# A change to a kernel

A Trainium2 kernel in Tile for eight cores. Each change is traced through the code before it is run; then its result is given, and at the end why.

## The reference

~~~python
import numpy as np
import jax
import jax.numpy as jnp
def _softmax(x, axis=-1):
    return jax.nn.softmax(x, axis=axis)
def _gelu(x):
    return jax.nn.gelu(x, approximate=True)
def _silu(x):
    return jax.nn.silu(x)
def _sigmoid(x):
    return jax.nn.sigmoid(x)
def _layernorm(x, axis=-1, eps=1e-05):
    m = jnp.mean(x, axis=axis, keepdims=True)
    v = jnp.var(x, axis=axis, keepdims=True)
    return (x - m) / jnp.sqrt(v + eps)
def _scatter_add(tgt, idx, src, axis=0):
    return tgt.at[idx].add(src)
def _segment_sum(src, seg, n):
    return jax.ops.segment_sum(src, seg, n)
kernel_name = 'mk_seq_preln_d1_jaxref_r4_1837bf'
def setup_float32(seed: int=0):
    np.random.seed(seed)
    _w = jnp.asarray
    def _L0_attn_setup():
        import jax, jax.numpy as jnp
        import numpy as np
        MAX_WAVELENGTH = 10000.0
        NEG_INF = -1000000000.0
        def apply_rope(x):
            S, D = (x.shape[1], x.shape[-1])
            inv_freq = 1.0 / MAX_WAVELENGTH ** (jnp.arange(0, D, 2, dtype=jnp.float32) / D)
            t = jnp.arange(S, dtype=jnp.float32)[:, None] * inv_freq[None, :]
            emb = jnp.concatenate([t, t], axis=-1)
            cos = jnp.cos(emb)[None, :, None, :].astype(x.dtype)
            sin = jnp.sin(emb)[None, :, None, :].astype(x.dtype)
            x1, x2 = jnp.split(x, 2, axis=-1)
            rotated = jnp.concatenate([-x2, x1], axis=-1)
            return x * cos + rotated * sin
        key = jax.random.key(0)
        k1, k2, k3 = jax.random.split(key, 3)
        B, S, dim = (2, 512, 256)
        x = jax.random.normal(k1, (B, S, dim), dtype=jnp.float32)
        w_qkv = jax.random.normal(k2, (dim, 3 * dim), dtype=jnp.float32) * dim ** (-0.5)
        w_proj = jax.random.normal(k3, (dim, dim), dtype=jnp.float32) * dim ** (-0.5)
        b_proj = jnp.zeros((dim,), dtype=jnp.float32)
        return {'x': x, 'w_qkv': w_qkv, 'w_proj': w_proj, 'b_proj': b_proj}
    _L0_attn_in = _L0_attn_setup()
    def _L0_ffn_setup():
        import jax, jax.numpy as jnp
        import numpy as np
        INPUT_SIZE = 256
        OUTPUT_SIZE = 256
        key = jax.random.key(0)
        kx, kt, kp, ktn, kpn = jax.random.split(key, 5)
        x = jax.random.normal(kx, (8, 512, INPUT_SIZE), dtype=jnp.float32)
        theta = jax.random.normal(kt, (INPUT_SIZE, OUTPUT_SIZE), dtype=jnp.float32) * 0.02
        phi = jax.random.normal(kp, (INPUT_SIZE, OUTPUT_SIZE), dtype=jnp.float32) * 0.02
        theta_noise = jax.random.normal(ktn, (INPUT_SIZE, OUTPUT_SIZE), dtype=jnp.float32) * 0.01
        phi_noise = jax.random.normal(kpn, (INPUT_SIZE, OUTPUT_SIZE), dtype=jnp.float32) * 0.01
        return {'x': x, 'theta': theta, 'phi': phi, 'theta_noise': theta_noise, 'phi_noise': phi_noise}
    _L0_ffn_in = _L0_ffn_setup()
    _d = {'L0_attn_x': _L0_attn_in['x'], 'L0_attn_w_qkv': _L0_attn_in['w_qkv'], 'L0_attn_w_proj': _L0_attn_in['w_proj'], 'L0_attn_b_proj': _L0_attn_in['b_proj'], 'L0_ffn_theta': _L0_ffn_in['theta'], 'L0_ffn_phi': _L0_ffn_in['phi'], 'L0_ffn_theta_noise': _L0_ffn_in['theta_noise'], 'L0_ffn_phi_noise': _L0_ffn_in['phi_noise']}
    _x0 = _d['L0_attn_x']
    _d['L0_attn_x'] = jax.random.normal(jax.random.fold_in(jax.random.key(0), 1), (4, 2048, 256), dtype=_x0.dtype)
    del _x0
    return _d
def reference_float32(L0_attn_x, L0_attn_w_qkv, L0_attn_w_proj, L0_attn_b_proj, L0_ffn_theta, L0_ffn_phi, L0_ffn_theta_noise, L0_ffn_phi_noise):
    def _L0_attn_ref(x, w_qkv, w_proj, b_proj):
        import jax, jax.numpy as jnp
        import numpy as np
        MAX_WAVELENGTH = 10000.0
        NEG_INF = -1000000000.0
        def apply_rope(x):
            S, D = (x.shape[1], x.shape[-1])
            inv_freq = 1.0 / MAX_WAVELENGTH ** (jnp.arange(0, D, 2, dtype=jnp.float32) / D)
            t = jnp.arange(S, dtype=jnp.float32)[:, None] * inv_freq[None, :]
            emb = jnp.concatenate([t, t], axis=-1)
            cos = jnp.cos(emb)[None, :, None, :].astype(x.dtype)
            sin = jnp.sin(emb)[None, :, None, :].astype(x.dtype)
            x1, x2 = jnp.split(x, 2, axis=-1)
            rotated = jnp.concatenate([-x2, x1], axis=-1)
            return x * cos + rotated * sin
        B, S, dim = x.shape
        heads = 16
        head_dim = dim // heads
        scale = head_dim ** (-0.5)
        qkv = x @ w_qkv
        qkv = qkv.reshape(B, S, 3, heads, head_dim)
        Q, K, V = (qkv[:, :, 0], qkv[:, :, 1], qkv[:, :, 2])
        Q = apply_rope(Q)
        K = apply_rope(K)
        attn = jnp.einsum('bqhd,bkhd->bhqk', Q, K) * scale
        causal = jnp.tril(jnp.ones((S, S), dtype=bool))[None, None]
        attn = jnp.where(causal, attn, jnp.asarray(NEG_INF, attn.dtype))
        attn = jax.nn.softmax(attn, axis=-1)
        out = jnp.einsum('bhqk,bkhd->bqhd', attn, V).reshape(B, S, dim)
        return out @ w_proj + b_proj
    def _L0_ffn_ref(x, theta, phi, theta_noise, phi_noise):
        import jax, jax.numpy as jnp
        import numpy as np
        INPUT_SIZE = 256
        OUTPUT_SIZE = 256
        real = jnp.einsum('bti,io->bto', x, jnp.cos(theta + theta_noise))
        imag = jnp.einsum('bti,io->bto', x, jnp.sin(phi + phi_noise))
        return jnp.sqrt(real * real + imag * imag)
    x = L0_attn_x
    x = x + _L0_attn_ref(_layernorm(x, axis=-1), L0_attn_w_qkv, L0_attn_w_proj, L0_attn_b_proj)
    x = x + _L0_ffn_ref(_layernorm(x, axis=-1), L0_ffn_theta, L0_ffn_phi, L0_ffn_theta_noise, L0_ffn_phi_noise)
    return x
_drawn_inputs = setup_float32
def setup_float32(seed=0):
    import zlib
    import numpy as np
    out = dict(_drawn_inputs(seed))
    spreads = {'L0_attn_b_proj': (0.0, 0.1)}
    factors = {'L0_ffn_theta': 8.0, 'L0_ffn_theta_noise': 8.0}
    for name, (base, spread) in spreads.items():
        noise = np.random.default_rng([zlib.crc32(name.encode()), seed]).standard_normal(out[name].shape)
        drawn = base * np.exp(spread * noise) if base else spread * noise
        out[name] = jnp.asarray(drawn.astype(out[name].dtype))
    for name, factor in factors.items():
        out[name] = (out[name] * factor).astype(out[name].dtype)
    return out
def setup_inputs():
    return {k: jnp.asarray(v).astype(jnp.bfloat16) for k, v in setup_float32(0).items()}
def reference(**inputs):
    out = reference_float32(**{k: v.astype(jnp.float32) for k, v in inputs.items()})
    return jax.tree.map(lambda v: v.astype(jnp.bfloat16), out)
~~~

## The kernel

This version passes the check below. Parts that the changes do not touch are left out, as marked.

~~~python
from contextlib import ExitStack
import numpy as np
import concourse.bass as bass
from concourse import mybir
from concourse.replica_groups import get_cc_xor_peer_info
FP32 = mybir.dt.float32
BF16 = mybir.dt.bfloat16
I32 = mybir.dt.int32
ACT = mybir.ActivationFunctionType
ALU = mybir.AluOpType
ENG = mybir.EngineType
S = 2048
D = 256
H = 16
HD = 16
NCH = 4
TWO_PI = 6.283185307179586
SUM_LO = 1e-20
SUM_HI = 1e20
def input_shard_spec():
    return {"L0_attn_x": (("core_a", "core_b"), None, None)}
def _tables():
# ... lines 23 to 26 left out
    ext = np.tile(np.concatenate([np.cos(ang), np.sin(ang)], 0), (4, 1)).astype(bf)
# ... lines 28 to 36 left out
    bc = np.zeros((128, 4, 128))
# ... lines 38 to 41 left out
    sel = np.zeros((128, 128))
# ... lines 43 to 47 left out
def kernel(tc, ins, outs):
# ... lines 49 to 69 left out
    ):
        stack.enter_context(tc.manual_schedule(engines={ENG.Activation, ENG.PE, ENG.DVE, ENG.Pool}))
        xs = [cst.tile([128, 4, D], BF16, name=f"xs{c}") for c in range(NCH)]
        rope = [cst.tile([128, 512], BF16, name=f"rope{c}") for c in range(NCH)]
        ropeq = [cst.tile([128, 256], BF16, name=f"ropeq{c}") for c in range(NCH)]
        early_sb = cst.tile([128, 256], BF16, name="early_sb")
        late_sb = cst.tile([128, 1152], BF16, name="late_sb")
        ident, ssum = early_sb[:, 0:128], early_sb[:, 128:256]
        gat = lambda g: late_sb[:, g * 128 : g * 128 + 128]
        bcm = lambda g: late_sb[:, 512 + g * 128 : 640 + g * 128]
        sel = late_sb[:, 1024:1152]
        mask = cst.tile([128, 64], BF16, name="mask")
        mask2 = cst.tile([128, 2, 512], BF16, name="mask2")
        w_sb = cst.tile([128, 2, 3 * D], BF16, name="w_sb")
        wp_sb = cst.tile([128, 4, D], BF16, name="wp_sb")
        b_sb = cst.tile([1, D], BF16, name="b_sb")
        onec = cst.tile([128, 1], BF16, name="onec")
        nc.vector.memset(onec[:], 1.0)
        ones = cst.tile([1, 128], BF16, name="ones")
        nc.vector.memset(ones[:], 1.0)
        th = cst.tile([128, 4, 2, D], BF16, name="th")
        xown = cst.tile([128, 8, D], BF16, name="xown")
        zero = cst.tile([128, 512], BF16, name="zero")
        nc.vector.memset(zero[:], 0.0)
        mhalf = cst.tile([128, 4], FP32, name="mhalf")
# ... lines 95 to 97 left out
        def load_x(c, n=1):
            w = 4 // n
            for i in range(n):
                nc.sync.dma_start(
                    out=xs[c][:, i * w : i * w + w, :], in_=xv[:, 4 * c + i * w : 4 * c + i * w + w, :]
                )
        def load_rope(c):
            nc.sync.dma_start(out=rope[c][:], in_=rope_d[:, c * 512 : c * 512 + 512])
            nc.sync.dma_start(
                out=ropeq[c][:],
                in_=own_d[bass.ds(par, 1), :, c * 256 : c * 256 + 256].rearrange("q p n -> (q p) n"),
            )
        def load_x0(eng, i):
            eng.dma_start(out=xs[0][:, 2 * i : 2 * i + 2, :], in_=xv[:, 2 * i : 2 * i + 2, :])
        load_x0(nc.sync, 0)
# ... lines 113 to 132 left out
        warm = sps.tile([128, 2, 512], FP32, name="s")
        for i in range(10):
            nc.tensor.matmul(warm[:, i % 2, :], lhsT=zero[:, 0:128], rhs=zero[:], start=True, stop=True)
        wext = cst.tile([128, 2, 32, 32], BF16, name="wext")
        def expand_w():
            for kt in range(2):
                wv = w_sb[:, kt, 0:512].rearrange("p (h d) -> p h d", d=16)
                nc.vector.tensor_copy(wext[:, kt, :, 0:16], wv)
                nc.vector.tensor_copy(wext[:, kt, :, 24:32], wv[:, :, 0:8])
                nc.vector.tensor_scalar(wext[:, kt, :, 16:24], wv[:, :, 8:16], -1.0, None, ALU.mult)
        def wx(kind, kt, g):
            return wext[:, kt, 16 * kind + 4 * g : 16 * kind + 4 * g + 4, :].rearrange("p h d -> p (h d)")
        cs = cst.tile([128, 2, 2, D], BF16, name="cs")
        tf = wk.tile([128, 2, 512], FP32, name="tf", bufs=1)
        tn = wk.tile([128, 2, 512], I32, name="tn", bufs=1)
        half = wk.tile([128, 512], FP32, name="half", bufs=1)
        ang = {}
        def angle_sum():
            ang["ps"] = ps = sps.tile([128, 2, 512], FP32, name="s")
            for k in range(2):
                for j in range(2):
                    nc.tensor.matmul(
                        ps[:, k, :],
                        lhsT=ident,
                        rhs=th[:, 2 * k + j, :, :].rearrange("p a n -> p (a n)"),
                        start=j == 0,
                        stop=j == 1,
                    )
        def angle_round(k):
            nc.scalar.activation(tn[:, k], ang["ps"][:, k, :], ACT.Copy, scale=1.0 / TWO_PI)
        def angle_wrap(k):
            nc.vector.scalar_tensor_tensor(tf[:, k], tn[:, k], -TWO_PI, ang["ps"][:, k, :], ALU.mult, ALU.add)
        def angle_sin():
            nc.scalar.activation(half[:], tf[:, 0], ACT.Sin, scale=0.5)
            nc.scalar.activation(cs[:, :, 1, :], tf[:, 1].rearrange("p (a n) -> p a n", a=2), ACT.Sin)
        def angle_cos():
            h2 = half[:].rearrange("p (a n) -> p a n", a=2)
            nc.vector.scalar_tensor_tensor(cs[:, :, 0, :], h2, 2.0, h2, ALU.mult, ALU.mult)
        def load_late_weights():
            nc.gpsimd.memset(wp_sb[:], 0.0)
            for h in range(4):
                nc.gpsimd.dma_start(
                    out=wp_sb[32 * h : 32 * h + 16, :, :],
                    in_=wproj.rearrange("(g h d) n -> h d g n", g=4, h=4)[h],
                )
            nc.gpsimd.dma_start(out=b_sb[:], in_=bproj.rearrange("(o n) -> o n", o=1))
        xnT = [cst.tile([128, 2, 512], BF16, name=f"xnT{c}") for c in range(NCH)]
        kx = [cst.tile([128, 4, 512], BF16, name=f"kx{c}") for c in range(NCH)]
        qx = [cst.tile([128, 4, 256], BF16, name=f"qx{c}") for c in range(NCH)]
        vx = [cst.tile([128, 4, H, 32], BF16, name=f"vx{c}") for c in range(NCH)]
        rbuf = cst.tile([128, 4, 8, 2, D], BF16, name="rbuf")
        def ln_stats(src, n, tag):
            st = wk.tile([128, n, 6], FP32, name=f"st{tag}")
            mv = wk.tile([128, n, 2], FP32, name=f"mv{tag}")
            for i in range(n):
                nc.vector.bn_stats(st[:, i, :], src(i))
            for i in range(n):
                nc.vector.bn_aggr(mv[:, i, :], st[:, i, :])
            rs = wk.tile([128, n], FP32, name=f"rs{tag}")
            nc.gpsimd.tensor_scalar(rs[:], mv[:, :, 1], 1e-5, None, ALU.add)
            nc.gpsimd.tensor_tensor(rs[:], rs[:], mhalf[:, 0:n], ALU.pow)
            return mv, rs
        def sbank(dt=FP32):
            return sps.tile([128, 2, 512] if dt == FP32 else [128, 2, 1024], dt, name="s")
        turn = [0]
        def bank(early, dt=FP32):
            turn[0] += 1
            if early and turn[0] % 2:
                return sbank(dt)[:, 0, :]
            return bgps.tile([128, 512] if dt == FP32 else [128, 1024], dt, name="bg")[:]
        def prep_tasks(c, early):
            xn = wk.tile([128, 4, D], BF16, name="xn")
            qe = wk.tile([128, 4, 256], BF16, name="qe")
            sv = {}
            def stats():
                sv["s"] = ln_stats(lambda i: xs[c][:, i, :], 4, "a")
            def apply():
                mv, rs = sv["s"]
                for i in range(4):
                    eng = nc.vector if c == 0 or (c == 1 and i < 2) else nc.gpsimd
                    eng.tensor_scalar(
                        xn[:, i, :], xs[c][:, i, :], mv[:, i, 0:1], rs[:, i : i + 1], ALU.subtract, ALU.mult
                    )
            def vinit():
                nc.gpsimd.memset(vx[c][:, :, :, 17:32], 0.0)
                nc.gpsimd.memset(vx[c][:, :, :, 16:17], 1.0)
            def tr():
                tp = bank(early, BF16).rearrange("p (a t n) -> p a t n", a=2, t=4)
                for dt in range(2):
                    for t in range(4):
                        nc.tensor.transpose(tp[:, dt, t, :], xn[:, t, dt * 128 : dt * 128 + 128], ident)
                nc.vector.tensor_copy(xnT[c][:].rearrange("p a n -> p (a n)"), tp.rearrange("p a t n -> p (a t n)"))
            def k(g):
                kp = bank(early)
                for dt in range(2):
                    nc.tensor.matmul(kp, lhsT=wx(1, dt, g), rhs=xnT[c][:, dt, :], start=dt == 0, stop=dt == 1)
                nc.vector.tensor_mul(kx[c][:, g, :], kp, rope[c][:])
# ... lines 230 to 245 left out
            def q2(gp):
# ... lines 247 to 257 left out
                else:
                    nc.vector.tensor_copy(dst, qs)
            def v(tp):
                vp = bank(early)
                for t in range(2):
# ... lines 263 to 274 left out
        ob = {}
        on = {}
        acc2 = accps.tile([128, 2, 256], FP32, name="acc")
        def attn_steps(c, g):
# ... lines 279 to 287 left out
            if g == 0:
                ob[c] = wk.tile([128, 4, 256], BF16, name="ob")
            for step in steps:
                width = step[-1][2] + step[-1][1]
                pts = []
                def score(hp, step=step, width=width, pts=pts):
                    if True:
# ... lines 295 to 306 left out
                        pt = ptp.tile([128, 2, 512], BF16, name="pt")
                        nc.scalar.activation(pt[:, :, 0:width], sp[:, :, 0:width], ACT.Exp, scale=0.25)
                        pts.append(pt)
                def maskit(step=step, pts=pts):
                    for pt in pts:
                        if step[0][0] == 4 * c:
                            p2 = pt[:].rearrange("p h (s n) -> p h s n", s=2)[:, :, :, 0:64]
                            nc.vector.tensor_tensor(
                                p2, p2, mask[:].unsqueeze(1).unsqueeze(1).broadcast_to([128, 2, 2, 64]), ALU.mult
                            )
                            p1 = pt[:, :, 448:512]
                            nc.vector.tensor_tensor(p1, p1, mask[:].unsqueeze(1).broadcast_to([128, 2, 64]), ALU.mult)
                        elif step[0][0] == 4 * c + 2:
                            p1 = pt[:, :, 0:64]
                            meng.tensor_tensor(p1, p1, mask[:].unsqueeze(1).broadcast_to([128, 2, 64]), ALU.mult)
                def value(step=step, pts=pts, seen=seen):
                    acc = acc2[:, g % 2, :]
                    for i, (kb, w, col) in enumerate(step):
                        for h in range(4):
                            nc.tensor.matmul(
                                acc[32 * h : 32 * h + 32, 256 - w : 256],
                                lhsT=vx[kb // 4][:, kb % 4, 4 * g + h, :],
# ... lines 329 to 331 left out
                                tile_position=(0, 32 * h),
                                skip_group_check=True,
                            )
                    if seen + len(step) == nseg:
                        if c == NCH - 1 and g == 3:
                            for t in range(2):
                                nc.vector.tensor_copy(
                                    ob[c][:, g, t * 128 : t * 128 + 128], acc[:, t * 128 : t * 128 + 128]
                                )
                        else:
                            nc.vector.tensor_copy(ob[c][:, g, :], acc)
                res.append((score, maskit, value))
                seen += len(step)
            return res
        okay = cst.tile([128, 256], BF16, name="okay")
        nc.gpsimd.memset(okay[:], 1.0)
        def check_sums(rec):
            n = rec.shape[0]
            ok = okay[0:n, :]
            for lim, op in ((1.0 / SUM_HI, ALU.is_ge), (1.0 / SUM_LO, ALU.is_le)):
                eq = wk.tile([128, 256], BF16, name="eq")
                nc.gpsimd.tensor_scalar(eq[0:n, :], rec, lim, None, op)
                nc.gpsimd.tensor_tensor(ok, ok, eq[0:n, :], ALU.mult)
        flag = cst.tile([1, 16], I32, name="flag")
        nc.gpsimd.memset(flag[:], 0)
        flags = cst.tile([1, 8, 16], I32, name="flags")
        nc.gpsimd.memset(flags[:], 0)
        idle = cst.tile([1, 16], BF16, name="idle")
        idles = cst.tile([1, 8, 16], BF16, name="idles")
        nc.gpsimd.memset(idles[:], 0.0)
        anyflag = cst.tile([1, 1], I32, name="anyflag")
        us = {}
        def unsafe_min():
            us["red"] = red = wk.tile([128, 1], BF16, name="red")
            nc.vector.tensor_reduce(red[:], okay[:], mybir.AxisListType.X, ALU.min)
        def unsafe_count():
            us["cnt"] = cnt = bank(False)[0:1, 0:1]
            nc.tensor.matmul(cnt, lhsT=us["red"][:], rhs=onec[:], start=True, stop=True)
        def unsafe_flag():
            nc.vector.tensor_scalar(flag[:, 0:1], us["cnt"], 127.5, None, ALU.is_lt)
        def share_flag():
            cc = col["cc"]
            cc.remote_dma_broadcast_einops(flags[:], flag[:], remote_sem=cc.sems[-1], repeat="R p f -> S p R f")
            cc.wait_inc(cc.sems[-1], 16, acquire=[flags[:]])
        def any_flag():
            nc.vector.tensor_reduce(anyflag[:], flags[:, :, 0], mybir.AxisListType.X, ALU.max)
        def redo(c, t):
            acc = wk.tile([128, 4, 128], BF16, name="redo_o", bufs=1)
            sc = wk.tile([128, 2048], FP32, name="redo_s", bufs=1)
            pr = wk.tile([128, 2048], BF16, name="tn", bufs=1)
            neg = wk.tile([128, 512], FP32, name="half", bufs=1)
            nk = 512 * c + 512
            nc.vector.tensor_scalar(neg[:], mask2[:, t, :], -1.0, 1e30, ALU.add, ALU.mult)
            for g in range(4):
                for h in range(4):
                    r0 = 32 * h
                    for j in range(c + 1):
                        sp = bank(False)
                        nc.tensor.matmul(
                            sp,
                            lhsT=qx[c][r0 : r0 + 32, g, t * 128 : t * 128 + 128],
                            rhs=kx[j][r0 : r0 + 32, g, :],
                            start=True,
                            stop=True,
                            tile_position=(r0, 0),
                        )
                        dst = sc[:, j * 512 : j * 512 + 512]
                        if j < c:
                            nc.vector.tensor_copy(dst, sp)
                        else:
                            nc.vector.tensor_mul(dst, sp, mask2[:, t, :])
                            nc.vector.tensor_add(dst, dst, neg[:])
                    mx = wk.tile([128, 1], FP32, name="redo_x")
                    nc.vector.tensor_reduce(mx[:], sc[:, 0:nk], mybir.AxisListType.X, ALU.max)
                    nc.vector.tensor_scalar(mx[:], mx[:], -0.25, None, ALU.mult)
                    ls = wk.tile([128, 1], FP32, name="redo_l")
                    nc.scalar.activation(
                        pr[:, 0:nk], sc[:, 0:nk], ACT.Exp, bias=mx[:, 0:1], scale=0.25, accum_out=ls[:]
                    )
                    nc.vector.reciprocal(ls[:], ls[:])
                    nc.vector.tensor_scalar(pr[:, 0:nk], pr[:, 0:nk], ls[:, 0:1], None, ALU.mult)
                    op = bank(False)
                    for j in range(c + 1):
                        tp = sbank(BF16)[:, 0, 0:512]
                        for b in range(4):
                            col = j * 512 + b * 128
                            nc.tensor.transpose(tp[:, b * 128 : b * 128 + 128], pr[:, col : col + 128], ident)
                        pT = wk.tile([128, 512], BF16, name="redo_t")
                        nc.vector.tensor_copy(pT[:], tp)
                        for b in range(4):
                            nc.tensor.matmul(
                                op[r0 : r0 + 32, 0:128],
                                lhsT=vx[j][:, b, 4 * g + h, :],
                                rhs=pT[:, b * 128 : b * 128 + 128],
                                start=j == 0 and b == 0,
                                stop=j == c and b == 3,
                                tile_position=(0, r0),
                            )
                    nc.vector.tensor_copy(acc[r0 : r0 + 32, g, :], op[r0 : r0 + 32, 0:128])
            again = finish(c, t, acc)
            for k in ("proj", "center", "flip", "ffn", "total", "root", "close"):
                again[k]()
        def fallback():
            val = nc.values_load(anyflag[0:1, 0:1], min_val=0, max_val=1)
            with tc.If(val != 0, preferred_fallthrough_block=False):
                cc = col["cc"]
                nc.gpsimd.memset(rbuf[0:1].rearrange("p b t q d -> p (b t q) d")[:, :, 0:1], 0.0)
                nc.gpsimd.tensor_copy(idle[:], rbuf[0:1, 0, 0, 0, 0:16])
                cc.remote_dma_broadcast_einops(idles[:], idle[:], remote_sem=cc.sems[4], repeat="R p f -> S p R f")
                cc.wait_inc(cc.sems[4], 16, acquire=[idles[:]], block_collective=True)
                nc.gpsimd.tensor_copy(rbuf[0:1, 0, :, 0, 0:1], idles[0:1, :, 0:1])
                for c in range(NCH):
                    for t in range(2):
                        redo(c, t)
                send(3, range(8))
        def norm(c, gs):
            st = {}
            def n1():
                lp = bank(False)
                for g in gs:
                    nc.tensor.matmul(
                        lp[:, 0:256], lhsT=gat(g), rhs=ob[c][:, g, :], start=g == gs[0], stop=g == gs[-1]
                    )
                st["rec"] = rec = wk.tile([128, 256], BF16, name="rec")
                if len(gs) < 4:
                    nc.gpsimd.memset(rec[:], 0.0)
                with nc.allow_low_precision("bf16 like the probabilities"):
                    for t in range(2):
                        sl = (slice(0, 32 * len(gs)), slice(t * 128, t * 128 + 128))
                        nc.vector.reciprocal(rec[sl], lp[sl])
                check_sums(rec[0 : 32 * len(gs), :])
            def n2(gp):
                if gp[0] == 0:
                    on[c] = wk.tile([128, 4, 256], BF16, name="on")
                bp = bank(False)
                for i, g in enumerate(gp):
                    nc.tensor.matmul(bp[:, i * 256 : i * 256 + 256], lhsT=bcm(g), rhs=st["rec"][:], start=True, stop=True)
                n = len(gp)
                nc.vector.tensor_mul(
                    on[c][:, gp[0] : gp[0] + n, :],
                    bp[:, 0 : 256 * n].rearrange("p (g n) -> p g n", g=n),
                    ob[c][:, gp[0] : gp[0] + n, :],
                )
            return n1, n2
        def finish(c, t, again=None):
            st = {}
            tail = c == NCH - 1 and again is None
            tt = 2 * c + t
            def proj(gs=range(4)):
                if gs[0] == 0:
                    st["pp"] = (sbank()[:, t, :] if tail else bank(False))[:, 0:256]
                    nc.tensor.matmul(st["pp"], lhsT=ones[:], rhs=b_sb[:], start=True, stop=False)
                for g in gs:
                    nc.tensor.matmul(
                        st["pp"],
                        lhsT=on[c][:, g, t * 128 : t * 128 + 128] if again is None else again[:, g, :],
                        rhs=wp_sb[:, g, :],
                        start=False,
                        stop=g == 3,
                    )
            def center():
                st["x1"] = x1 = wk.tile([128, D], FP32, name=f"x1{t}")
                nc.vector.tensor_add(x1[:], st["pp"], xown[:, tt, :])
                bs = wk.tile([128, 6], FP32, name=f"bs{t}")
                mv = wk.tile([128, 2], FP32, name=f"mw{t}")
                nc.vector.bn_stats(bs[:], x1[:])
                nc.vector.bn_aggr(mv[:], bs[:])
                st["xc"] = xc = wk.tile([128, D], BF16, name=f"xc{t}")
                nc.vector.tensor_scalar(xc[:], x1[:], mv[:, 0:1], None, ALU.subtract)
                st["rs"] = rs = wk.tile([128, 1], FP32, name=f"rt{t}")
                nc.gpsimd.tensor_scalar(rs[:], mv[:, 1:2], 1e-5, None, ALU.add)
                nc.gpsimd.tensor_tensor(rs[:], rs[:], mhalf[:, 0:1], ALU.pow)
            def flip():
                tp = (sbank(BF16)[:, t, :] if tail else bank(False, BF16))[:, 0:256]
                for dt in range(2):
                    nc.tensor.transpose(tp[:, dt * 128 : dt * 128 + 128], st["xc"][:, dt * 128 : dt * 128 + 128], ident)
                st["xT"] = wk.tile([128, 2, 128], BF16, name=f"xT{t}")
                nc.vector.tensor_copy(st["xT"][:].rearrange("p a n -> p (a n)"), tp)
            def ffn():
                fp = sbank()[:, t, :] if tail else bank(False)
                for dt in range(2):
                    nc.tensor.matmul(
                        fp,
                        lhsT=st["xT"][:, dt, :],
                        rhs=cs[:, dt].rearrange("p a n -> p (a n)"),
                        start=dt == 0,
                        stop=dt == 1,
                    )
                st["sq"] = sq = wk.tile([128, 512], FP32, name=f"sq{t}", bufs=1)
                if tail:
                    nc.scalar.activation(sq[:], fp, ACT.Square)
                else:
                    f = wk.tile([128, 512], FP32, name="f", bufs=1)
                    nc.vector.tensor_copy(f[:], fp)
                    nc.gpsimd.tensor_tensor(sq[:], f[:], f[:], ALU.mult)
            def total():
                st["v"] = v = wk.tile([128, D], FP32, name=f"v{t}", bufs=1)
                nc.vector.scalar_tensor_tensor(
                    v[:], st["sq"][:, 0:256], 1e-30, st["sq"][:, 256:512], ALU.max, ALU.add
                )
            def root():
                v = st["v"]
                if tail:
                    nc.scalar.activation(v[:], v[:], ACT.Sqrt)
                else:
                    nc.scalar.activation(v[:], v[:], ACT.Ln)
                    nc.scalar.activation(v[:], v[:], ACT.Exp, scale=0.5)
            def close():
                nc.vector.scalar_tensor_tensor(
                    rbuf[:, 0, tt, 0, :], st["v"][:], st["rs"][:, 0:1], st["x1"][:], ALU.mult, ALU.add
                )
            return dict(proj=proj, center=center, flip=flip, ffn=ffn, total=total, root=root, close=close)
        ov = out.rearrange("b (t r q) d -> r b t (q d)", q=2, r=128)
        col = {}
        def rbuf_init():
            nc.sync.dma_start(
                out=rbuf[:].rearrange("p b t q d -> p (b t) (q d)"), in_=zero[:].unsqueeze(1).broadcast_to([128, 32, 512])
            )
        def open_collective():
            col["cc"] = stack.enter_context(
                tc.collective(replica_groups=[list(range(8))], shared_outs=[rbuf[:], flags[:], idles[:]], sems=6)
            )
        n_inc = 0
        for r in range(1, 8):
            n_inc += bin(get_cc_xor_peer_info(r, r).peer_dma_mask).count("1")
        def send(i, ts):
            cc = col["cc"]
            for arm in tc.SwitchCoreId([ENG.Pool]):
                r = arm.logical % 8
                if r == 0:
                    if i == 0:
                        cc.wait_entry_barrier(synchronizes=[rbuf[:], flags[:], idles[:]])
                    cc.wait_inc(cc.sems[i], n_inc * len(ts), acquire=[rbuf[:, :, ts[0] : ts[-1] + 1]])
                else:
                    to = get_cc_xor_peer_info(arm.logical, r, node_id_4=arm.node_id_4)
                    for t in ts:
                        cc.remote_dma(
                            rbuf[:, r // 2, t, r % 2, :],
                            rbuf[:, 0, t, 0, :],
                            remote_sem=cc.sems[i],
                            pid=to.peer_pid,
                            routing_id=to.peer_routing_id,
                            dma_engine_mask=to.peer_dma_mask,
                        )
            for b in range(4):
                nc.sync.dma_start(
                    out=ov[:, b, ts[0] : ts[-1] + 1, :],
                    in_=rbuf[:, b, ts[0] : ts[-1] + 1].rearrange("p t q d -> p t (q d)"),
                )
        P = [prep_tasks(c, c < 2) for c in range(NCH)]
        F = [[finish(c, t) for t in range(2)] for c in range(NCH)]
        P[0]["stats"]()
        expand_w()
        P[0]["apply"]()
        load_late_weights()
        for c in range(NCH):
            P[c]["vinit"]()
        angle_sum()
# ... lines 590 to 600 left out
        N = {c: norm(c, [0, 1, 2, 3]) for c in range(3)}
        N3 = norm(3, [0, 1, 2])
        def fin(c, key):
            for t in range(2):
                F[c][t][key]()
        def f1(c, t):
            F[c][t]["proj"]()
            F[c][t]["center"]()
        plan = {
            0: {
# ... lines 611 to 635 left out
            2: {
# ... lines 637 to 640 left out
                4: [(P[2], "q1", 1)],
                5: [(F[0][0], "flip")],
                6: [(P[2], "k", 1)],
                7: [(P[2], "q2", 1)],
                8: [(F[0][1], "flip")],
                9: [(N[1][0],)],
                10: [(N[1][1], [0, 1])],
                11: [(N[1][1], [2, 3])],
                12: [(F[0][0], "ffn")],
                13: [(P[2], "k", 2), (P[3], "stats")],
                14: [(F[0][1], "ffn"), (P[3], "apply")],
                15: [(P[2], "k", 3)],
                16: [(fin, 0, "total")],
                17: [(f1, 1, 0)],
                18: [(fin, 0, "root")],
                19: [(P[3], "tr")],
                20: [(f1, 1, 1), (fin, 0, "close")],
                21: [(P[3], "q1", 0), (open_collective,)],
                22: [(P[3], "k", 0)],
                23: [(P[3], "q2", 0)],
            },
            3: {
                0: [(P[3], "v", 0)],
                1: [(F[1][0], "flip")],
                2: [(P[3], "v", 1)],
                3: [(F[1][1], "flip")],
                4: [(P[3], "q1", 1)],
                5: [(F[1][0], "ffn")],
                6: [(P[3], "k", 1)],
                7: [(P[3], "q2", 1)],
                8: [(F[1][1], "ffn")],
                9: [(N[2][0],)],
                10: [(N[2][1], [0, 1])],
                11: [(N[2][1], [2, 3]), (fin, 1, "total")],
                12: [(P[3], "k", 2)],
                13: [(fin, 1, "root")],
                14: [(P[3], "k", 3)],
                15: [(fin, 1, "close"), (send, 0, range(4))],
                17: [(f1, 2, 0)],
                18: [(f1, 2, 1)],
                19: [(F[2][0], "flip")],
                20: [(F[2][1], "flip")],
                21: [(F[2][0], "ffn")],
                22: [(F[2][1], "ffn")],
                25: [(fin, 2, "total")],
                26: [(N3[0],)],
                27: [(N3[1], [0, 1]), (fin, 2, "root")],
                28: [(N3[1], [2])],
                29: [(fin, 2, "close"), (send, 1, range(4, 6))],
            },
        }
        flow = []
        for c in range(NCH):
            i = 0
            for g in range(4):
# ... lines 696 to 698 left out
        for i, (step, tasks) in enumerate(flow):
            step[0](0)
            step[0](1)
            for f in tasks:
                if isinstance(f[0], dict):
                    f[0][f[1]](*f[2:])
                else:
                    f[0](*f[1:])
            if i >= 1:
                flow[i - 1][0][1]()
            if i >= 2:
                flow[i - 2][0][2]()
        T = F[3]
        for t in range(2):
            T[t]["proj"](range(3))
        flow[-2][0][2]()
        flow[-1][0][1]()
        flow[-1][0][2]()
        lp = sbank()
        rec = wk.tile([128, 256], FP32, name="rec3")
        for t in range(2):
            sl = slice(t * 128, t * 128 + 128)
            nc.tensor.matmul(lp[:, t, 0:128], lhsT=sel, rhs=ob[3][:, 3, sl], start=True, stop=True)
            nc.scalar.activation(rec[:, sl], lp[:, t, 0:128], ACT.Ln)
            nc.scalar.activation(rec[:, sl], rec[:, sl], ACT.Exp, scale=-1.0)
            nc.vector.tensor_mul(on[3][:, 3, sl], ob[3][:, 3, sl], rec[:, sl])
            T[t]["proj"](range(3, 4))
        check_sums(rec[:])
        nc.scalar.preload_act_table_set("sqrt_and_others")
        fin(3, "center")
        fin(3, "flip")
        unsafe_min()
        fin(3, "ffn")
        unsafe_count()
        unsafe_flag()
        share_flag()
        for k in ("total", "root"):
            fin(3, k)
        for t in range(2):
            T[t]["close"]()
        send(2, [6, 7])
        any_flag()
        fallback()
~~~

## The check

Each version is built for the chip and then run in the instruction-level simulator with its race detector on. The run must end, and the outputs must be finite and agree with the reference within bounds. A version can fail by a data race, a semaphore race, a deadlock, NaN or inf, wrong values, a read of memory that it has not written, or a refusal by the build. The simulator fills memory that was never written with NaN and refuses most reads of bytes that still belong to an earlier tile. Tile gives a tile its slot at its first write; tiles of one tag take their slots in the order in which the code first writes them, while other ready work may be reordered; a deadlock over slots is found when the kernel is built.

## Change 1, to the kernel above

~~~diff
--- before.py
+++ after.py
@@ -364,11 +364,16 @@
         def unsafe_min():
             us["red"] = red = wk.tile([128, 1], BF16, name="red")
             nc.vector.tensor_reduce(red[:], okay[:], mybir.AxisListType.X, ALU.min)
-        def unsafe_count():
-            us["cnt"] = cnt = bank(False)[0:1, 0:1]
+        def unsafe_last(sums):
+            lim = wk.tile([128, 256], FP32, name="lim", bufs=1)
+            eq = wk.tile([128, 256], BF16, name="eq")
+            num = wk.tile([128, 1], FP32, name="num", bufs=1)
+            nc.vector.tensor_scalar(lim[:], sums, SUM_LO, SUM_HI, ALU.max, ALU.min)
+            nc.vector.scalar_tensor_tensor(eq[:], lim[:], 1.0, sums, ALU.mult, ALU.is_equal, accum_out=num[:])
+            nc.vector.scalar_tensor_tensor(us["red"][:], num[:], 255.5, us["red"][:], ALU.is_ge, ALU.mult)
+        def unsafe_flag(cnt):
             nc.tensor.matmul(cnt, lhsT=us["red"][:], rhs=onec[:], start=True, stop=True)
-        def unsafe_flag():
-            nc.vector.tensor_scalar(flag[:, 0:1], us["cnt"], 127.5, None, ALU.is_lt)
+            nc.vector.tensor_scalar(flag[:, 0:1], cnt, 127.5, None, ALU.is_lt)
         def share_flag():
             cc = col["cc"]
             cc.remote_dma_broadcast_einops(flags[:], flag[:], remote_sem=cc.sems[-1], repeat="R p f -> S p R f")
@@ -437,13 +442,13 @@
                 cc = col["cc"]
                 nc.gpsimd.memset(rbuf[0:1].rearrange("p b t q d -> p (b t q) d")[:, :, 0:1], 0.0)
                 nc.gpsimd.tensor_copy(idle[:], rbuf[0:1, 0, 0, 0, 0:16])
-                cc.remote_dma_broadcast_einops(idles[:], idle[:], remote_sem=cc.sems[4], repeat="R p f -> S p R f")
-                cc.wait_inc(cc.sems[4], 16, acquire=[idles[:]], block_collective=True)
+                cc.remote_dma_broadcast_einops(idles[:], idle[:], remote_sem=cc.sems[5], repeat="R p f -> S p R f")
+                cc.wait_inc(cc.sems[5], 16, acquire=[idles[:]], block_collective=True)
                 nc.gpsimd.tensor_copy(rbuf[0:1, 0, :, 0, 0:1], idles[0:1, :, 0:1])
                 for c in range(NCH):
                     for t in range(2):
                         redo(c, t)
-                send(3, range(8))
+                send(4, range(8))
         def norm(c, gs):
             st = {}
             def n1():
@@ -475,11 +480,10 @@
             return n1, n2
         def finish(c, t, again=None):
             st = {}
-            tail = c == NCH - 1 and again is None
             tt = 2 * c + t
             def proj(gs=range(4)):
                 if gs[0] == 0:
-                    st["pp"] = (sbank()[:, t, :] if tail else bank(False))[:, 0:256]
+                    st["pp"] = bank(False)[:, 0:256]
                     nc.tensor.matmul(st["pp"], lhsT=ones[:], rhs=b_sb[:], start=True, stop=False)
                 for g in gs:
                     nc.tensor.matmul(
@@ -502,13 +506,13 @@
                 nc.gpsimd.tensor_scalar(rs[:], mv[:, 1:2], 1e-5, None, ALU.add)
                 nc.gpsimd.tensor_tensor(rs[:], rs[:], mhalf[:, 0:1], ALU.pow)
             def flip():
-                tp = (sbank(BF16)[:, t, :] if tail else bank(False, BF16))[:, 0:256]
+                tp = bank(False, BF16)[:, 0:256]
                 for dt in range(2):
                     nc.tensor.transpose(tp[:, dt * 128 : dt * 128 + 128], st["xc"][:, dt * 128 : dt * 128 + 128], ident)
                 st["xT"] = wk.tile([128, 2, 128], BF16, name=f"xT{t}")
                 nc.vector.tensor_copy(st["xT"][:].rearrange("p a n -> p (a n)"), tp)
             def ffn():
-                fp = sbank()[:, t, :] if tail else bank(False)
+                fp = bank(False)
                 for dt in range(2):
                     nc.tensor.matmul(
                         fp,
@@ -518,12 +522,9 @@
                         stop=dt == 1,
                     )
                 st["sq"] = sq = wk.tile([128, 512], FP32, name=f"sq{t}", bufs=1)
-                if tail:
-                    nc.scalar.activation(sq[:], fp, ACT.Square)
-                else:
-                    f = wk.tile([128, 512], FP32, name="f", bufs=1)
-                    nc.vector.tensor_copy(f[:], fp)
-                    nc.gpsimd.tensor_tensor(sq[:], f[:], f[:], ALU.mult)
+                f = wk.tile([128, 512], FP32, name="f", bufs=1)
+                nc.vector.tensor_copy(f[:], fp)
+                nc.gpsimd.tensor_tensor(sq[:], f[:], f[:], ALU.mult)
             def total():
                 st["v"] = v = wk.tile([128, D], FP32, name=f"v{t}", bufs=1)
                 nc.vector.scalar_tensor_tensor(
@@ -531,16 +532,111 @@
                 )
             def root():
                 v = st["v"]
-                if tail:
-                    nc.scalar.activation(v[:], v[:], ACT.Sqrt)
-                else:
-                    nc.scalar.activation(v[:], v[:], ACT.Ln)
-                    nc.scalar.activation(v[:], v[:], ACT.Exp, scale=0.5)
+                nc.scalar.activation(v[:], v[:], ACT.Ln)
+                nc.scalar.activation(v[:], v[:], ACT.Exp, scale=0.5)
             def close():
                 nc.vector.scalar_tensor_tensor(
                     rbuf[:, 0, tt, 0, :], st["v"][:], st["rs"][:, 0:1], st["x1"][:], ALU.mult, ALU.add
                 )
             return dict(proj=proj, center=center, flip=flip, ffn=ffn, total=total, root=root, close=close)
+        wpc = cst.tile([128, 4, D], BF16, name="wpc")
+        bc = cst.tile([1, D], BF16, name="bc")
+        xc = cst.tile([128, 2, D], BF16, name="xc_own")
+        def center_weights():
+            ws = wk.tile([128, 4], FP32, name="ws", bufs=1)
+            nc.vector.tensor_reduce(ws[:], wp_sb[:], mybir.AxisListType.X, ALU.add)
+            nc.vector.tensor_scalar(ws[:], ws[:], 1.0 / D, None, ALU.mult)
+            for g in range(4):
+                nc.gpsimd.tensor_scalar(wpc[:, g, :], wp_sb[:, g, :], ws[:, g : g + 1], None, ALU.subtract)
+            bs = wk.tile([1, 1], FP32, name="bsum", bufs=1)
+            nc.vector.tensor_reduce(bs[:], b_sb[:], mybir.AxisListType.X, ALU.add)
+            nc.vector.tensor_scalar(bs[:], bs[:], 1.0 / D, None, ALU.mult)
+            nc.gpsimd.tensor_scalar(bc[:], b_sb[:], bs[:, 0:1], None, ALU.subtract)
+        def center_own():
+            st = wk.tile([128, 2, 6], FP32, name="st_own", bufs=1)
+            mv = wk.tile([128, 2, 2], FP32, name="mv_own", bufs=1)
+            for t in range(2):
+                nc.vector.bn_stats(st[:, t, :], xown[:, 6 + t, :])
+                nc.vector.bn_aggr(mv[:, t, :], st[:, t, :])
+                nc.gpsimd.tensor_scalar(xc[:, t, :], xown[:, 6 + t, :], mv[:, t, 0:1], None, ALU.subtract)
+        class Tail:
+            def __init__(self):
+                self.st = [{}, {}]
+            def flipped(self, t, gs):
+                if gs[0] == 0:
+                    if t == 0:
+                        self.pT = bank(False).rearrange("p (t a n) -> p t a n", t=2, a=2)
+                    for dt in range(2):
+                        dst = self.pT[:, t, dt, :]
+                        sl = slice(dt * 128, dt * 128 + 128)
+                        nc.tensor.matmul(
+                            dst, lhsT=bc[:, sl], rhs=ones[:], start=t + dt == 0, stop=False, skip_group_check=True
+                        )
+                        nc.tensor.matmul(
+                            dst, lhsT=xc[:, t, sl], rhs=ident, start=False, stop=False, skip_group_check=True
+                        )
+                for dt in range(2):
+                    for g in gs:
+                        nc.tensor.matmul(
+                            self.pT[:, t, dt, :],
+                            lhsT=wpc[:, g, dt * 128 : dt * 128 + 128],
+                            rhs=on[3][:, g, t * 128 : t * 128 + 128],
+                            start=False,
+                            stop=g == 3,
+                            skip_group_check=True,
+                        )
+            def direct(self, t, gs):
+                dst = self.pp[t]
+                if gs[0] == 0:
+                    nc.tensor.matmul(dst, lhsT=ones[:], rhs=b_sb[:], start=t == 1, stop=False, skip_group_check=True)
+                    nc.tensor.matmul(
+                        dst, lhsT=ident, rhs=xown[:, 6 + t, :], start=False, stop=False, skip_group_check=True
+                    )
+                for g in gs:
+                    nc.tensor.matmul(
+                        dst,
+                        lhsT=on[3][:, g, t * 128 : t * 128 + 128],
+                        rhs=wp_sb[:, g, :],
+                        start=False,
+                        stop=g == 3,
+                        skip_group_check=True,
+                    )
+            def spread(self, t):
+                bs = wk.tile([128, 6], FP32, name=f"bs{t}")
+                mv = wk.tile([128, 2], FP32, name=f"mw{t}")
+                nc.vector.bn_stats(bs[:], self.pp[t])
+                nc.vector.bn_aggr(mv[:], bs[:])
+                self.st[t]["rs"] = rs = wk.tile([128, 1], FP32, name=f"rt{t}")
+                nc.gpsimd.tensor_scalar(rs[:], mv[:, 1:2], 1e-5, None, ALU.add)
+                nc.gpsimd.tensor_tensor(rs[:], rs[:], mhalf[:, 0:1], ALU.pow)
+            def evac(self, t):
+                self.st[t]["xT"] = xT = wk.tile([128, 2, 128], BF16, name=f"xT{t}")
+                nc.vector.tensor_copy(xT[:], self.pT[:, t])
+            def ffn(self, t):
+                fp = self.fp[:, t, :]
+                for dt in range(2):
+                    nc.tensor.matmul(
+                        fp,
+                        lhsT=self.st[t]["xT"][:, dt, :],
+                        rhs=cs[:, dt].rearrange("p a n -> p (a n)"),
+                        start=dt == 0,
+                        stop=dt == 1,
+                    )
+            def square(self, t):
+                self.st[t]["sq"] = sq = wk.tile([128, 512], FP32, name=f"sq{t}", bufs=1)
+                nc.scalar.activation(sq[:], self.fp[:, t, :], ACT.Square)
+            def total(self, t):
+                sq = self.st[t]["sq"]
+                self.st[t]["v"] = v = wk.tile([128, D], FP32, name=f"v{t}", bufs=1)
+                nc.vector.scalar_tensor_tensor(v[:], sq[:, 0:256], 1e-30, sq[:, 256:512], ALU.max, ALU.add)
+            def root(self, t):
+                v = self.st[t]["v"]
+                nc.scalar.activation(v[:], v[:], ACT.Sqrt)
+            def close(self, t):
+                nc.vector.scalar_tensor_tensor(
+                    rbuf[:, 0, 6 + t, 0, :], self.st[t]["v"][:], self.st[t]["rs"][:, 0:1], self.pp[t], ALU.mult, ALU.add
+                )
+        T = Tail()
         ov = out.rearrange("b (t r q) d -> r b t (q d)", q=2, r=128)
         col = {}
         def rbuf_init():
@@ -549,12 +645,12 @@
             )
         def open_collective():
             col["cc"] = stack.enter_context(
-                tc.collective(replica_groups=[list(range(8))], shared_outs=[rbuf[:], flags[:], idles[:]], sems=6)
+                tc.collective(replica_groups=[list(range(8))], shared_outs=[rbuf[:], flags[:], idles[:]], sems=7)
             )
         n_inc = 0
         for r in range(1, 8):
             n_inc += bin(get_cc_xor_peer_info(r, r).peer_dma_mask).count("1")
-        def send(i, ts):
+        def send(i, ts, engs=(nc.sync,)):
             cc = col["cc"]
             for arm in tc.SwitchCoreId([ENG.Pool]):
                 r = arm.logical % 8
@@ -573,13 +669,11 @@
                             routing_id=to.peer_routing_id,
                             dma_engine_mask=to.peer_dma_mask,
                         )
-            for b in range(4):
-                nc.sync.dma_start(
-                    out=ov[:, b, ts[0] : ts[-1] + 1, :],
-                    in_=rbuf[:, b, ts[0] : ts[-1] + 1].rearrange("p t q d -> p t (q d)"),
-                )
+            for t in ts:
+                eng = engs[t % len(engs)]
+                eng.dma_start(out=ov[:, :, t, :], in_=rbuf[:, :, t].rearrange("p b q d -> p b (q d)"))
         P = [prep_tasks(c, c < 2) for c in range(NCH)]
-        F = [[finish(c, t) for t in range(2)] for c in range(NCH)]
+        F = [[finish(c, t) for t in range(2)] for c in range(NCH - 1)]
         P[0]["stats"]()
         expand_w()
         P[0]["apply"]()
@@ -672,8 +766,8 @@
                 9: [(N[2][0],)],
                 10: [(N[2][1], [0, 1])],
                 11: [(N[2][1], [2, 3]), (fin, 1, "total")],
-                12: [(P[3], "k", 2)],
-                13: [(fin, 1, "root")],
+                12: [(P[3], "k", 2), (center_weights,)],
+                13: [(fin, 1, "root"), (center_own,)],
                 14: [(P[3], "k", 3)],
                 15: [(fin, 1, "close"), (send, 0, range(4))],
                 17: [(f1, 2, 0)],
@@ -687,6 +781,8 @@
                 27: [(N3[1], [0, 1]), (fin, 2, "root")],
                 28: [(N3[1], [2])],
                 29: [(fin, 2, "close"), (send, 1, range(4, 6))],
+                30: [(T.flipped, 0, range(3))],
+                31: [(T.flipped, 1, range(3)), (unsafe_min,)],
             },
         }
         flow = []
@@ -708,34 +804,49 @@
                 flow[i - 1][0][1]()
             if i >= 2:
                 flow[i - 2][0][2]()
-        T = F[3]
-        for t in range(2):
-            T[t]["proj"](range(3))
+        T.pp = [acc2[:, 0, :], None]
+        T.direct(0, range(3))
         flow[-2][0][2]()
         flow[-1][0][1]()
         flow[-1][0][2]()
         lp = sbank()
+        T.fp = sbank()
+        T.pp[1] = lp[:, 1, 0:256]
+        sums = lp[:, 0, 0:256]
         rec = wk.tile([128, 256], FP32, name="rec3")
+        tok = [slice(t * 128, t * 128 + 128) for t in range(2)]
         for t in range(2):
-            sl = slice(t * 128, t * 128 + 128)
-            nc.tensor.matmul(lp[:, t, 0:128], lhsT=sel, rhs=ob[3][:, 3, sl], start=True, stop=True)
-            nc.scalar.activation(rec[:, sl], lp[:, t, 0:128], ACT.Ln)
-            nc.scalar.activation(rec[:, sl], rec[:, sl], ACT.Exp, scale=-1.0)
-            nc.vector.tensor_mul(on[3][:, 3, sl], ob[3][:, 3, sl], rec[:, sl])
-            T[t]["proj"](range(3, 4))
-        check_sums(rec[:])
+            nc.tensor.matmul(sums[:, tok[t]], lhsT=sel, rhs=ob[3][:, 3, tok[t]], start=True, stop=True)
+        T.direct(1, range(3))
+        for t in range(2):
+            nc.scalar.activation(rec[:, tok[t]], sums[:, tok[t]], ACT.Ln)
+        for t in range(2):
+            nc.scalar.activation(rec[:, tok[t]], rec[:, tok[t]], ACT.Exp, scale=-1.0)
         nc.scalar.preload_act_table_set("sqrt_and_others")
-        fin(3, "center")
-        fin(3, "flip")
-        unsafe_min()
-        fin(3, "ffn")
-        unsafe_count()
-        unsafe_flag()
+        for t in range(2):
+            nc.vector.tensor_mul(on[3][:, 3, tok[t]], ob[3][:, 3, tok[t]], rec[:, tok[t]])
+        for t in range(2):
+            T.flipped(t, [3])
+        T.direct(0, [3])
+        T.evac(0)
+        T.ffn(0)
+        T.evac(1)
+        T.direct(1, [3])
+        T.ffn(1)
+        for t in range(2):
+            T.spread(t)
+        for t in range(2):
+            T.square(t)
+        unsafe_last(sums)
+        T.total(0)
+        T.root(0)
+        T.total(1)
+        T.root(1)
+        T.close(0)
+        T.close(1)
+        unsafe_flag(lp[0:1, 0, 256:257])
+        send(2, [6])
+        send(3, [7], (nc.scalar,))
         share_flag()
-        for k in ("total", "root"):
-            fin(3, k)
-        for t in range(2):
-            T[t]["close"]()
-        send(2, [6, 7])
         any_flag()
         fallback()
~~~

### Trace

1. Hunks in order.
   - `unsafe_count` goes. `unsafe_last(sums)` is new, with tags `lim`, `eq`, `num`, and rewrites `us["red"]`. `unsafe_flag(cnt)` now takes its PSUM cell as an argument.
   - Fallback: idle broadcast moves from semaphore 4 to 5, its send from 3 to 4.
   - `finish`: the `tail` branches go, so all of it uses `bank(False)`.
   - New: `wpc`, `bc`, `xc_own`, `center_weights`, `center_own`, class `Tail`.
   - `sems=6` becomes 7. `send` takes engines and issues one output DMA per tile. `F` loses c=3.
   - Plan for c=3 gains entries at 12, 13, 30, 31.
   - The tail is rewritten over `acc2[:, 0, :]`, `lp`, `T.fp` and `pT`, with `send(2, [6])`, `send(3, [7], (nc.scalar,))`, then `share_flag`.

2. Semaphore indices. Sends use 0, 1, 2, 3; the fallback send uses 4; idles use 5; `cc.sems[-1]` is now 6. That is seven distinct ones. Rank 0 waits for `n_inc * len(ts)`: n_inc for [6], n_inc for [7]. Each of the seven peers issues one `remote_dma` per t on that same index, so the counts match and no semaphore serves two waits.

3. Does the new order on Pool hang across cores? Ranks 1 to 7 issue tiles 6 and 7 without waiting, then share the flag. Rank 0 waits on 2 and 3, then shares its flag. The peers' flag waits need rank 0, which needs only sends already issued. There is no cycle. The scalar-queue output DMA waits on Pool's acquire; Pool needs nothing later on ACT, since `root(1)` precedes it.

4. Output DMA shapes: `ov[:, :, t, :]` is [128, 4, 512]; `rbuf[:, :, t]` is [128, 4, 2, 256], rearranged to [128, 4, 512]. They agree. `engs[t % len(engs)]` with one engine gives index 0 for t=7. Plain DMA from scalar is HWDGE, which is legal. The fallback's `memset(rbuf[0:1]...)` touches bytes these DMAs read; Tile orders that write after the read because both name `rbuf`.

5. Slots of tag `s`. The old tail held two `pp` tiles and `lp` at once (`proj(range(3))` twice, then `lp`, with `pp` read later in `center`), and that code passed. Hence at least three slots, two banks each. The new tail holds `lp` and `T.fp`, two tiles. With six banks there and one for `acc2`, tag `bg` may have just one bank, so that case is worth testing.

6. With one `bg` bank, does `pT` block anyone? It is first written at plan step 30. `N3[1], [2]` at 28 is the last earlier user, and its DVE read is issued there. Step 29 (`close`, `send`) uses no bank, and 31 uses `unsafe_min`, which has none. After the loop no `bank(False)` call is made until `fallback`; the removed `unsafe_count` bank is replaced by `lp[0:1, 0, 256:257]`. `evac(1)` frees `pT` well before that.

7. Written bits in `pT` (512 fp32, one bank). The first matmul, t=0, dt=0, has `start=t + dt == 0`, M=128, and clears all four quadrants of the bank. The other three 128-column regions find clear bits, overwrite, then add. For t=1 at step 31 nothing starts again, so t=0 sums survive. The final [3] matmuls add. Good.

8. Values of `pT`: `bc` spread over tokens, plus `xc` transposed by `ident`, plus `wpc` against `on[3]`. Row means of the weights, the bias mean and the mean of x are each removed, so the result is the centred x1, transposed. Padding rows of `wp_sb` are zero, so their `wpc` rows are zero. `on[3]` blocks 0 to 2 are written at 27 and 28, before 30. `wpc` and `bc` are written at 12 and `xc` at 13.

9. The risky place: `direct(0, range(3))` in `acc2[:, 0, :]` with `start=t == 1`, false for t=0. The half holds the sum of g=2. Does the new group add to it? The 32 plan keys mean 8 steps for each g. At loop end `value` has run through `flow[-3]`, so six of g=3's steps are issued. The `start=` line of `value` is left out. If the first segment of g=3 starts its group, each h clears the whole 2 KiB bank in its quadrant, as the Trainium skill's PSUM page states, half 0 included. Then `direct(0)` overwrites. Under a rule that started only even g, g=2's bits would remain; the printed lines cannot exclude it, and no guess is made.

10. Order around it: g=2's copy to `ob` was issued before g=3's values, and Tile holds the PE write behind that read. The two remaining g=3 `value` calls write half 1 without needing another clear. PE issues them in order, and Tile serializes DVE copies against PE on that bank.

11. `lp`: `sums` uses bank 0, two column halves each with `start=True`; the second clears bits but not data. `pp[1]` is in bank 1 with its own `start=t == 1`, so it clears nothing of bank 0. The count at column 256 clears bits of bank 0 after `unsafe_last` has read `sums`. `T.fp` has one bank per t.

12. In-order engines. PE: `flipped` [3], `direct(0,[3])`, `ffn(0)` (needs `evac(0)`), `direct(1,[3])`, `ffn(1)` (needs `evac(1)`). DVE: multiplications, `evac(0)`, `evac(1)`, `spread`, `unsafe_last`, `total`. `evac` needs only `flipped`, issued earlier. ACT squares before `total`, then `root`. No cycle.

13. Operands. The first `scalar_tensor_tensor` in `unsafe_last` and the one in `close` take one PSUM tensor and one SBUF tensor, within the PSUM page's limit. `bn_stats` reads PSUM on DVE. Pool touches only SBUF (`mv`, `wp_sb`, `xown`). `num` is FP32; if the accumulator adds, 256 equal elements give 256 ≥ 255.5. That the accumulator adds is not stated by the Trainium skill for this form.

14. The limit check now clamps `sums` to SUM_LO..SUM_HI, the reciprocal of the old test, on the same 128 partitions. `unsafe_min` at 31 follows N3's `check_sums` at 26, the last writer of `okay`. `unsafe_last` writes all of `lim` before reading it.

15. `rs` comes from `pp` variance, and `close` forms v·rs + x1 with x1 in PSUM, as before. Square and Sqrt follow the preload, after both Exps. New constant tiles come to about 3.5 KiB and work tiles little more; the total cannot be formed.

16. Forecast: no certain fault was found. The riskiest access is `direct(0, range(3))`, whose clean overwrite depends on g=3's start in a line left out; the two halves `acc2[:, g % 2, :]` with eight steps per g make it consistent. The accumulator of `unsafe_last` comes second. The version is expected to pass, with wrong values as the main alternative.

Verdict before the run: it passes the check (chance of passing: 76 in 100).

### Result

The version passed the check.

## Why change 1 passed

A near version gave wrong values:

~~~text
AssertionError: relative error 1.711754e-01 > 2e-2
assert 0.17117537260453905 < 0.02
~~~

From that version to this one:

~~~diff
--- before.py
+++ after.py
@@ -570,5 +570,7 @@
                         dst = self.pT[:, t, dt, :]
                         sl = slice(dt * 128, dt * 128 + 128)
-                        nc.tensor.matmul(dst, lhsT=bc[:, sl], rhs=ones[:], start=True, stop=False, skip_group_check=True)
+                        nc.tensor.matmul(
+                            dst, lhsT=bc[:, sl], rhs=ones[:], start=t + dt == 0, stop=False, skip_group_check=True
+                        )
                         nc.tensor.matmul(
                             dst, lhsT=xc[:, t, sl], rhs=ident, start=False, stop=False, skip_group_check=True
@@ -587,5 +589,5 @@
                 dst = self.pp[t]
                 if gs[0] == 0:
-                    nc.tensor.matmul(dst, lhsT=ones[:], rhs=b_sb[:], start=True, stop=False, skip_group_check=True)
+                    nc.tensor.matmul(dst, lhsT=ones[:], rhs=b_sb[:], start=t == 1, stop=False, skip_group_check=True)
                     nc.tensor.matmul(
                         dst, lhsT=ident, rhs=xown[:, 6 + t, :], start=False, stop=False, skip_group_check=True
~~~

The change breaks most easily where several accumulation groups share a PSUM bank. The deciding rule is from the PSUM page: a start clears the written bits of the whole 2 KiB bank in each quadrant it writes, and a later matmul overwrites where the bit is clear.

`pT` packs four 128-column groups into one bank. `start=t + dt == 0` clears once; the others find clear bits, overwrite, then add. With `start=True` (hunk 1), the dt=1 start clears the bits of dt=0, so the first `wpc` matmul of dt=0 replaces the bias and `xc` part. The t=1 starts then clear both groups of t=0, and `T.flipped(t, [3])` leaves only block 3 there.

In `acc2`, `T.direct(0, range(3))` runs before `flow[-2][0][2]()` and `flow[-1][0][2]()`. `start=t == 1` spares the open sum in `acc2[:, 1, :]`; a start (hunk 2) would make the first of those two calls overwrite it. That half 0 has clear bits by then rests on the start flag of `value`, which is left out.

The message, a relative error of 0.171 against 2e-2, is finite wrong values, as such lost sums give. How much each hunk contributes is not run.

On a chip. No chip run of this version is shown, and a pass in the simulator leaves that open.

The trace in hindsight. The forecast was right. Step 7 decided it, with 9 and 10 for `acc2`.

Step 3: "Rank 0 waits on 2 and 3, then shares its flag" is false. A default `cc.wait_inc` only declares the count and executes nothing; later accesses to the acquired `rbuf` slices wait. "waits on Pool's acquire" fails likewise: the output DMA on core 0 waits for the count itself. The conclusion of no cycle stands.

Step 9: "The 32 plan keys" is false: 29 keys are printed for c=3, the highest 31. Eight steps per g rests on left-out flow lines.

Step 15's "with x1 in PSUM, as before" holds for the formula only: before the change x1 was an SBUF tile of `wk`, and reading it from PSUM in `close` is new.

Step 16's clean overwrite in half 0 rested on the left-out start flag; the pass supports it. The pass alone does not settle step 13's doubt on `accum_out`: a count too low would only set the flag, and `fallback` would compute the output again. That the near version's wrong values were not repaired so suggests that the accumulator adds, in the simulator only.

To carry over. When a change packs several accumulation groups into one PSUM bank, or opens one beside an unfinished group, list every start in issue order and check that none falls between another group's first and last matmul in the same quadrants, and that each group without a start finds its bits clear.
